# A change to a kernel

A Trainium2 kernel in raw Bass. Each change is traced through the code before it is run; then its result is given, and at the end why.

## The inputs

From the reference program:

~~~python
kernel_name = 'mk_prb_d4_jaxref_r8_e15e8f'
~~~

The reference program's inputs, by name, type and shape:

~~~text
L0_attn_x: float32 [4, 1024, 128]
L0_attn_ln_w: float32 [128]
L0_attn_ln_b: float32 [128]
L0_attn_f_inW: float32 [512, 128]
L0_attn_f_convW: float32 [256, 1, 4]
L0_attn_f_convb: float32 [256]
L0_attn_f_xprojW: float32 [40, 256]
L0_attn_f_dtW: float32 [256, 8]
L0_attn_f_dtb: float32 [256]
L0_attn_f_A_log: float32 [256, 16]
L0_attn_f_Dskip: float32 [256]
L0_attn_f_outW: float32 [128, 256]
L0_attn_b_inW: float32 [512, 128]
L0_attn_b_convW: float32 [256, 1, 4]
L0_attn_b_convb: float32 [256]
L0_attn_b_xprojW: float32 [40, 256]
L0_attn_b_dtW: float32 [256, 8]
L0_attn_b_dtb: float32 [256]
L0_attn_b_A_log: float32 [256, 16]
L0_attn_b_Dskip: float32 [256]
L0_attn_b_outW: float32 [128, 256]
L0_attn_proj_W: float32 [128, 256]
L0_attn_proj_b: float32 [128]
L0_ffn_gate_w: float32 [8, 128]
L0_ffn_gate_b: float32 [8]
L0_ffn_expert_w: float32 [8, 128, 128]
L0_ffn_expert_b: float32 [8, 128]
L1_attn_w_q: float32 [128]
L1_attn_w_k: float32 [128]
L1_attn_w_v: float32 [128]
L1_attn_w_o: float32 [128]
L1_ffn_w1: float32 [8, 512, 128]
L1_ffn_b1: float32 [8, 512]
L1_ffn_w2: float32 [8, 128, 512]
L1_ffn_b2: float32 [8, 128]
L2_attn_W_in: float32 [812, 128]
L2_attn_W_out: float32 [128, 256]
L2_attn_dt_bias: float32 [4]
L2_attn_B_bias: float32 [4, 128]
L2_attn_C_bias: float32 [4, 128]
L2_attn_B_norm_w: float32 [128]
L2_attn_C_norm_w: float32 [128]
L2_attn_D_param: float32 [4]
L2_ffn_weight: float32 [128, 128]
L2_ffn_alpha: float32 [1]
L2_ffn_bias: float32 [128]
L3_attn_W_qkv: float32 [128, 384]
L3_attn_b_qkv: float32 [384]
L3_attn_W_out: float32 [128, 128]
L3_attn_b_out: float32 [128]
L3_ffn_router_w: float32 [8, 128]
L3_ffn_w1: float32 [8, 512, 128]
L3_ffn_b1: float32 [8, 512]
L3_ffn_w2: float32 [8, 128, 512]
L3_ffn_b2: float32 [8, 128]
~~~

## The kernel

This version passes the check below. Parts that the changes do not touch are left out, as marked.

~~~python
import itertools
from contextlib import ExitStack
import numpy as np
import concourse.bass as bass
from concourse import mybir
from concourse.alu_op_type import AluOpType as ALU
ACT = mybir.ActivationFunctionType
F32 = mybir.dt.float32
BF16 = mybir.dt.bfloat16
AX_X = mybir.AxisListType.X
ds = bass.ds
P = 128
B, S, D = 4, 1024, 128
# ... lines 14 to 58 left out
    def done(self, ins, name):
        self.emitted.append(name)
        assert self.order[:len(self.emitted)] == self.emitted, (name, self.order[len(self.emitted) - 1])
        ins.then_inc(self.sem, 1)
    def close(self):
        assert self.emitted == self.order, self.order[len(self.emitted):]
class Kit:
# ... lines 66 to 68 left out
        self.nc, self.ctx, self.ins, self.out = nc, ctx, ins, out
# ... lines 70 to 72 left out
    def sem(self, name):
        return self.ctx.enter_context(self.nc.semaphore(name))
    def sb(self, name, shape, dt=F32, ctx=None):
        return (ctx or self.ctx).enter_context(self.nc.sbuf_tensor(name, shape, dt))
def when(eng, steps, name, *rounds):
    eng.wait_ge(steps.sem, steps.at(name, *rounds))
def hold(k, eng):
    eng.sem_inc(k.held, 1)
class Stream:
    def __init__(self, k, name, names, lead=2):
        self.names, self.lead = names, lead
        self.sem, self.next = k.sem(name), 0
    def seed(self, eng):
        eng.sem_inc(self.sem, self.lead * len(self.names))
    def at(self, name, n):
        return n * len(self.names) + (self.lead * len(self.names) + self.names.index(name) + 1)
    def done(self, ins, name):
        assert self.names[self.next] == name, (self.names[self.next], name)
        self.next = (self.next + 1) % len(self.names)
        ins.then_inc(self.sem, 1)
SMALL = 12
def load_stage(k):
    nc, ins = k.nc, k.ins
    k.x_tm = k.sb("x_tm", [P, NT, D])
# ... lines 97 to 99 left out
    k.ones = k.sb("ones", [P, P])
# ... lines 101 to 104 left out
    with nc.Block() as block:
        @block.sync
        def _(sp):
            x = ins["x"].rearrange("b (j p) d -> p (b j) d", p=P)
            for g, loaded in enumerate(k.s_x):
                sp.dma_start(k.x_tm[:, g * 4:g * 4 + 4, :], x[:, g * 4:g * 4 + 4, :]).then_inc(loaded, 16)
# ... lines 111 to 131 left out
def norm_stage(k, tag, src, keep=None, loads=None):
    nc = k.nc
    with ExitStack() as ctx:
        stats = k.sb(f"{tag}_stats", [P, NT, 6], ctx=ctx)
        tmp = k.sb(f"{tag}_tmp", [P, 6, NT], ctx=ctx)
        xn = k.sb(f"{tag}_xn", [P, 2, 4, D], ctx=ctx)
# ... lines 138 to 221 left out
    def done(self, ins, name, i):
        self.count += 1
        assert self.count == self.at(name, i), (name, i)
        ins.then_inc(self.sem, 1)
def mamba_weights(k, ctx, E):
    ins = k.ins
    sb = lambda x, shape, dt=F32: k.sb("m_" + x, shape, dt, ctx=ctx)
    W = {"inz": sb("inw_z", [P, 2, DI]), "wk": E["wk"],
# ... lines 230 to 241 left out
        E[name] = flat3(W["hC"][:, 1])[:, at:at + size]
# ... lines 243 to 264 left out
    nc, ins = k.nc, k.ins
    with ExitStack() as ctx:
        sb = lambda x, shape, dt=F32: k.sb("f0_" + x, shape, dt, ctx=ctx)
# ... lines 268 to 422 left out
def mamba_stage(k, pad, W, E):
    nc, ins = k.nc, k.ins
    with ExitStack() as ctx:
        sb = lambda x, shape, dt=F32: k.sb("m_" + x, shape, dt, ctx=ctx)
# ... lines 427 to 476 left out
        with nc.Block() as block:
            @block.sync
            def _(sp):
# ... lines 480 to 483 left out
                for n in range(NST):
# ... lines 485 to 489 left out
                    sp.dma_start(rowB[:, n % 4, :], bc[i, s, chunk(i, x)].partition_broadcast(P)).then_inc(s_B[n % 4], 16)
# ... lines 491 to 495 left out
                    sp.dma_start(rowC[:, n % 4, :], bc[i, NS + s, chunk(i, x)].partition_broadcast(P)).then_inc(s_C[n % 4], 16)
# ... lines 497 to 610 left out
            def _(act):
                act.activation(An[:], An[:], ACT.Exp).then_inc(setup_act, 1)
                act.wait_ge(setup_pe, 1)
                act.copy(wc[:].rearrange("p d c n -> p (d c n)"), ps[:, bankP, :]).then_inc(setup_act, 1)
                def inputs(i, c):
                    d = ITEMS[i][0]
                    for t in range(NT_S):
# ... lines 618 to 621 left out
                        A_PREP.done(act.activation(u[:, i % 2, c, t * CH:t * CH + CH], ps[:, bankP + 1 - t, :], ACT.Silu,
                                                   bias=col[:, d, 0, c:c + 1]), f"u{c}{t}", i)
# ... lines 624 to 630 left out
                def step_parts(i, c):
                    d = ITEMS[i][0]
                    for t in range(NT_S):
# ... lines 634 to 640 left out
                        A_PREP.done(act.activation(delta[:, i % 2, c, cols], ps[:, bankP + 1 - t, :], ACT.Relu,
                                                   bias=col[:, d, 1, c:c + 1]), f"relu{c}{t}", i)
                        A_PREP.done(act.activation(soft[:, c, cols], ps[:, bankP + 1 - t, :], ACT.Abs,
                                                   bias=col[:, d, 1, c:c + 1]), f"abs{c}{t}", i)
# ... lines 645 to 715 left out
            def _(pool):
# ... lines 717 to 723 left out
                def product(n):
# ... lines 725 to 730 left out
                    pool.tensor_tensor(dBx[:, n % NBUF], du[:, i % 2, :, chunk(i, x)],
                                       rowB[:, n % 4, :].unsqueeze(1).to_broadcast([P, HALF, CH]), ALU.mult).then_inc(dbx, 1)
# ... lines 733 to 755 left out
            def _(dve):
# ... lines 757 to 802 left out
                def weigh(n):
# ... lines 804 to 807 left out
                    dve.tensor_tensor(hC[:, n % NBUF], h[:, n % NBUF],
                                      ps[:, bankC, :].unsqueeze(1).to_broadcast([P, HALF, CH]), ALU.mult).then_inc(hc_dve, 1)
# ... lines 810 to 849 left out
def moe0_weights(k, ctx):
    ins = k.ins
    sb = lambda x, shape, dt=F32: k.sb("e0_" + x, shape, dt, ctx=ctx)
    E = {"wk": sb("conv_w", [P, 2, CONV, DI]), "eb": sb("expert_b", [P, NE]), "projb": sb("proj_b", [P, 1]),
# ... lines 854 to 859 left out
def moe0_stage(k, E, loads):
    nc = k.nc
    with ExitStack() as ctx:
        sb = lambda x, shape, dt=F32: k.sb("e0_" + x, shape, dt, ctx=ctx)
# ... lines 864 to 885 left out
        with nc.Block() as block:
# ... lines 887 to 923 left out
            def _(dve):
# ... lines 925 to 937 left out
                def residual(i):
# ... lines 939 to 941 left out
                    for j in range(i * 4, i * 4 + 4):
                        bn = dve.bn_stats(stats[:, j, :], k.x_tm[:, j, :])
                    V.done(bn, f"bn{i}")
                def statistics(h):
# ... lines 946 to 949 left out
                    V.done(dve.tensor_tensor(tmp[:, 1, at], me, mo, ALU.subtract), f"diff{h}")
# ... lines 951 to 961 left out
                V.done(dve.tensor_tensor(col[:], E["eb"][:], scale[:], ALU.mult), "bias")
# ... lines 963 to 971 left out
                for g in range(HP2, parts):
                    when(dve, T, f"tr{g - 4}")
                    for t in range(4):
                        j = g * 4 + t
                        w = dve.tensor_scalar(rows[:, g % 4, t, :], k.x_tm[:, j, :], mean[:, j:j + 1], rstd[:, j:j + 1],
                                              ALU.subtract, ALU.mult)
                    V.done(w, f"w{g}")
            @block.scalar
            def _(act):
                def relu(i, e):
# ... lines 982 to 985 left out
                    A.done(act.activation(r[:, n % 4, :], k.ps[:, n % 4, :], ACT.Relu, scale=scale[:, e:e + 1],
                                          bias=col[:, e:e + 1]), f"relu{i}{e}")
                def deviation(h):
                    at = slice(h * half, h * half + half)
                    when(act, V, f"var{h}")
                    A.done(act.activation(tmp[:, 5, at], tmp[:, 4, at], ACT.Sqrt, bias=k.eps), f"std{h}")
# ... lines 992 to 994 left out
                when(act, V, "bias")
# ... lines 996 to 1006 left out
            def _(pool):
                when(pool, V, "rstd0")
                for g in range(HP2):
                    for t in range(4):
                        j = g * 4 + t
                        w = pool.tensor_scalar(rows[:, g % 4, t, :], k.x_tm[:, j, :], mean[:, j:j + 1], rstd[:, j:j + 1],
                                               ALU.subtract, ALU.mult)
# ... lines 1014 to 1016 left out
HEADS, HD = 16, D // 16
# ... lines 1018 to 1043 left out
def layer1_weights(k, ctx):
    ins = k.ins
    sb = lambda x, shape, dt=F32: k.sb("l1_" + x, shape, dt, ctx=ctx)
    W = {"w": sb("w", [P, 4]), "head": sb("head", [P, P]), "w1": sb("w1", [P, NE, DFF]),
         "w2": sb("w2", [P, NE, FT, D]), "b1": sb("b1", [P, NE, FT]), "b2": sb("b2", [P, NE, D])}
    W["small"], W["expert"] = k.sem("l1_small"), [k.sem(f"l1_expert{e}") for e in range(NE)]
    def loads(sp):
# ... lines 1051 to 1054 left out
        for e, loaded in enumerate(W["expert"]):
            sp.dma_start(W["w1"][:, e, :], ins["L1f_w1T"][:, e, :]).then_inc(loaded, 16)
            sp.dma_start(W["w2"][:, e], ins["L1f_w2T"][:, e]).then_inc(loaded, 16)
            if e == 1:
                sp.dma_start(W["b2"][:], ins["L1f_b2"].partition_broadcast(P)).then_inc(W["small"], 16)
        sp.wait_ge(W["small"], 64)
    return W, loads
def layer1_stage(k, W, loads):
    nc = k.nc
    with ExitStack() as ctx:
        sb = lambda x, shape, dt=F32: k.sb("l1_" + x, shape, dt, ctx=ctx)
# ... lines 1066 to 1083 left out
        V = Steps(k, "dve", ["diff", "ste", "qk", "head", *[f"p{q}" for q in range(ahead)]] + [
            name for q, (i, n, m) in enumerate(order) for name in
            [f"p{q + ahead}"] * (q + ahead < NPAIR) + [f"bias{q - 1}"] * (1 <= q <= NE)
# ... lines 1087 to 1093 left out
        done = lambda q: [f"sign%d%d" % completed(q)] if completed(q) else []
# ... lines 1095 to 1103 left out
        with nc.Block() as block:
            block.sync(loads)
            @block.vector
            def _(dve):
# ... lines 1108 to 1110 left out
                def deviations(i):
# ... lines 1112 to 1115 left out
                    V.done(dve.tensor_tensor(tmp[:, 1, at], me, mo, ALU.subtract), f"diff{i}")
# ... lines 1117 to 1133 left out
                def bias(e):
                    x = k.x_tm[:].rearrange("p (b e) d -> p b e d", b=B)[:, :, e, :]
                    V.done(dve.tensor_tensor(x, x, W["b2"][:, e:e + 1, :].to_broadcast([P, B, D]), ALU.add), f"bias{e}")
                def add(e):
                    when(dve, V, f"bias{e}")
                    when(dve, T, f"attended{e}0")
                    x = k.x_tm[:].rearrange("p (b e) d -> p b e d", b=B)[:, :, e, :]
# ... lines 1141 to 1143 left out
                    for b in range(B):
                        bn = dve.bn_stats(stats[:, e, b, :], k.x_tm[:, b * NE + e, :])
                    V.done(bn, f"bn{e}")
                def through(i, n):
                    a = acc[:, n, i, :]
                    when(dve, A, f"sign{i}{n}")
                    V.done(dve.tensor_tensor(a, a, o[:, i, n, :], ALU.subtract), f"f{i}{n}")
# ... lines 1151 to 1155 left out
                V.done(dve.tensor_tensor(sg[:], sg[:], W["w"][:], ALU.subtract), "diff")
# ... lines 1157 to 1165 left out
                for q, (i, n, m) in enumerate(order):
                    if q + ahead < NPAIR:
                        product(q + ahead)
                    if 1 <= q <= NE:
                        bias(q - 1)
# ... lines 1171 to 1197 left out
                for e in late:
                    when(dve, T, f"tr{e - 4}")
                    for b in range(B):
                        w = dve.tensor_scalar(rows[:, e % 4, b, :], k.x_tm[:, b * NE + e, :], mean[:, e, b:b + 1],
                                              rstd[:, e, b:b + 1], ALU.subtract, ALU.mult)
# ... lines 1203 to 1256 left out
            def _(act):
                def gelu(e, f):
# ... lines 1259 to 1261 left out
                    A.done(act.activation(h[:, e % NHID, f, :], k.ps[:, bank_h + f % 2, :], ACT.Gelu,
                                          bias=W["b1"][:, e, f:f + 1]), f"gelu{e}{f}")
# ... lines 1264 to 1273 left out
                def deviation(i):
                    at = slice(i * PER_HALF, i * PER_HALF + PER_HALF)
                    when(act, V, f"var{i}")
                    A.done(act.activation(tmp[:, 5, at], tmp[:, 4, at], ACT.Sqrt, bias=k.eps), f"std{i}")
# ... lines 1278 to 1282 left out
                for e in early:
                    for b in range(B):
                        w = act.activation(rows[:, e, b, :], k.x_tm[:, b * NE + e, :], ACT.Identity, scale=rstd[:, e, b:b + 1],
                                           bias=shift[:, e, b:b + 1])
# ... lines 1287 to 1293 left out
            def _(pool):
                for i in range(HALVES):
                    for n in range(B - 1):
                        a = acc[:, n, i, :]
                        when(pool, A, f"sign{i}{n}")
                        G.done(pool.tensor_tensor(a, a, o[:, i, n, :], ALU.subtract), f"f{i}{n}")
# ... lines 1300 to 1302 left out
                        G.done(pool.tensor_tensor(a, a, sg[:, 3:4].to_broadcast([P, CH]), ALU.mult), f"h{i}{n}")
# ... lines 1304 to 1307 left out
NANG = 32
Z0, X0, B0, SM0 = 0, DI2, 2 * DI2, 2 * DI2 + 2 * P
NSM = 3 * H2 + NANG
CPB = S // P
# ... lines 1312 to 1316 left out
def mamba3_gates_stage(k, L):
    nc = k.nc
    with ExitStack() as ctx:
        sb = lambda x, shape, dt=F32: k.sb("g2_" + x, shape, dt, ctx=ctx)
# ... lines 1321 to 1323 left out
        ang, turn = (sb(x, [P, CPB, B, H2 * NANG]) for x in ("ang", "turn"))
# ... lines 1325 to 1327 left out
        wt, nw, keep = L["ternary"], L["norm_w"], L["keep"]
        winT = L["winT"]
        groups, pairs = NT // 4, CPB // 2
# ... lines 1331 to 1336 left out
        T = Steps(k, "pe", ["wsum", *of("x")[:early], *(f"sm{n}" for n in range(4)), *of("x")[early:2 * early],
                            *(f"z{n}" for n in range(2 * NCH)), "cum", "end", "shift", *of("x")[2 * early:],
                            *(f"th{c}" for c in range(CPB))])
        V = Steps(k, "dve", ["delta", *of("ss", "rs", "bcn")[:3 * early], "pre", "preA", "relu", "nabs",
                             "pos", "neg", "tern", "weff", "winD", "sp", "u1", "u1b", "corr",
                             *(f"ang{c}" for c in range(CPB)),
# ... lines 1343 to 1345 left out
        G = Steps(k, "pool", ["qz", *of("bcw")[:early], *(f"run{c}" for c in range(2, CPB)), *of("bcw")[early:], "cend"])
# ... lines 1347 to 1353 left out
        with nc.Block() as block:
# ... lines 1355 to 1359 left out
            def _(pe):
# ... lines 1361 to 1371 left out
                T.done(pe.matmul(k.ps[:, 7, 0:1], k.ones[:], wsum[:, 0:1], start=True, stop=True), "wsum")
# ... lines 1373 to 1393 left out
                T.done(pe.matmul(k.ps[:, 5, 0:NT * H2], k.ones[:], flat(L["adt"][:]), start=True, stop=True), "end")
# ... lines 1395 to 1401 left out
                for c in range(CPB):
# ... lines 1403 to 1411 left out
                    if c == 1:
                        mm = pe.matmul(o, k.ones[:], ang[:, 0], start=False, stop=True)
                    if c >= 2:
                        when(pe, G, f"run{c}")
                        mm = pe.matmul(o, k.ones[:], turn[:, c], start=False, stop=True)
                    T.done(mm, f"th{c}")
            @block.scalar
            def _(act):
# ... lines 1420 to 1424 left out
                def deviation(u):
                    when(act, V, f"ss{u}")
                    A.done(act.activation(ssq[:, u * 8:u * 8 + 8], ssq[:, u * 8:u * 8 + 8], ACT.Sqrt, scale=1.0 / P,
                                          bias=k.eps), f"std{u}")
                A.done(act.activation(neg[:], wt[:], ACT.Abs, accum_out=wsum[:, 0:1]), "wabs")
# ... lines 1430 to 1437 left out
                A.done(act.activation(t2[:], t2[:], ACT.Exp), "exp")
                when(act, A, "exp")
                A.done(act.activation(t3[:], t2[:], ACT.Ln, bias=k.one), "ln")
                A.done(act.activation(lam[:], sm[:, :, 2 * H2:3 * H2], ACT.Exp, scale=-1.0), "etrap")
# ... lines 1442 to 1448 left out
                A.done(act.activation(L["cend"][:], small(k.ps[:, 5, 0:NT * H2]), ACT.Exp), "eend")
                when(act, V, "wb")
                A.done(act.activation(L["wb"][:], L["wb"][:], ACT.Exp), "ewb")
# ... lines 1452 to 1455 left out
                for n in range(pairs):
# ... lines 1457 to 1461 left out
                    A.done(act.activation(at(L["cos"]), turn[:, 2 * n:2 * n + 2], ACT.Sin, scale=-1.0, bias=k.halfpi),
                           f"cos{n}")
            @block.vector
            def _(dve):
# ... lines 1466 to 1468 left out
                def normalize(u):
# ... lines 1470 to 1474 left out
                    V.done(dve.tensor_tensor(eight(flat(L["bc"][:, u * 4:u * 4 + 4, :])), eight(half(u)),
                                             ssq[:, u * 8:u * 8 + 8].unsqueeze(2).to_broadcast([P, 8, P]), ALU.mult),
# ... lines 1477 to 1482 left out
                step(dve.tensor_tensor(pre[:, 0], sm[:, :, 0:H2], L["dt_bias"][:].unsqueeze(1).to_broadcast([P, NT, H2]),
# ... lines 1484 to 1488 left out
                step(dve.tensor_scalar(neg[:], wt[:], -1.0, wsum[:, 1:2], ALU.mult, ALU.is_gt), "pos")
                step(dve.tensor_scalar(wt[:], wt[:], wsum[:, 1:2], None, ALU.is_gt), "neg")
                step(dve.tensor_tensor(wt[:], wt[:], neg[:], ALU.subtract), "tern")
                step(dve.tensor_scalar(L["weff"][:], wt[:], L["alpha"][:], None, ALU.mult), "weff")
                step(dve.tensor_tensor(L["winD"][:], winT[:, X0:B0].rearrange("p (h n) -> p h n", h=H2),
                                       L["D"][:].unsqueeze(2).to_broadcast([P, H2, HP]), ALU.mult), "winD")
# ... lines 1495 to 1497 left out
                step(dve.scalar_tensor_tensor(out=flat(t3[:]), in0=flat(t3[:]), scalar=-1.0, in1=flat(t2[:]),
                                              op0=ALU.add, op1=ALU.subtract), "u1b")
                step(dve.tensor_tensor(t1[:], t1[:], t3[:], ALU.subtract), "corr")
                dt = t1[:, 0]
                for c in range(CPB):
                    pick = lambda x: x.rearrange("p (b c) n -> p b c n", b=B)[:, :, c]
                    V.done(dve.tensor_tensor(ang[:, c].rearrange("p b (h a) -> p b h a", h=H2),
                                             pick(sm[:, :, 3 * H2:]).unsqueeze(2).to_broadcast([P, B, H2, NANG]),
                                             pick(dt).unsqueeze(3).to_broadcast([P, B, H2, NANG]), ALU.mult), f"ang{c}")
# ... lines 1507 to 1521 left out
                step(dve.tensor_tensor(L["wb"][:], small(k.ps[:, 5, 0:NT * H2]), L["cum"][:], ALU.subtract), "wb")
# ... lines 1523 to 1528 left out
                for n in range(pairs):
# ... lines 1530 to 1533 left out
                    if n == 0:
                        when(dve, G, f"run{CPB - 1}")
# ... lines 1536 to 1542 left out
            def _(pool):
                def weigh(u):
                    when(pool, V, f"bcn{u}")
                    part = L["bc"][:, u * 4:u * 4 + 4, :]
                    G.done(pool.tensor_tensor(part, part, flat(nw[:]).unsqueeze(1).to_broadcast([P, 4, 2 * P]), ALU.mult),
                           f"bcw{u}")
                G.done(pool.memset(q[:, NT:, :], 0.0), "qz")
                for u in range(early):
                    weigh(u)
                for c in range(2, CPB):
                    when(pool, V, f"ang{c - 1}")
                    if c > 2:
# ... lines 1555 to 1560 stand in the diff
                G.done(pool.tensor_tensor(L["cend"][:], L["cend"][:], keep[:], ALU.mult), "cend")
        for s in (A, T, V, G):
            s.close()
def mamba3_chunks_stage(k, L):
    nc = k.nc
    with ExitStack() as ctx:
        sb = lambda x, shape, dt=F32: k.sb("c2_" + x, shape, dt, ctx=ctx)
        xs, xns = sb("x", [P, 2, DI2]), sb("xn", [P, 2, P])
        ta = sb("triu_adt", [P, H2, P])
        bch = sb("bch", [P, 2, 2, H2, P])
        pa, pb, pc, pd = (sb(f"rope{i}", [P, 2, H2, NANG]) for i in range(4))
        wt = sb("wt", [P, 2, H2, P])
        bw = sb("bw", [P, 2, H2, P])
        bF, cF, cFe = sb("bF", [P, H2, P]), sb("cF", [P, H2, P]), sb("cFe", [P, 2, H2, P])
        ebc, arg, E = sb("ebc", [P, 2, H2, P]), sb("arg", [P, H2, P]), sb("E", [P, 2, H2, P])
# ... lines 1576 to 1583 stand in the diff
        BV = Stream(k, "b_dve", ["g", "H", "x"])
        BG = Stream(k, "b_pool", ["Ht"])
        zero = k.sem("s_H_zero")
        trB, trC, cum, st, yb, xb, outb, stateb = range(8)
        def pipeline(step, eng):
            step(0, None, None, 0)
            step(1, 0, None, 1)
            for n in range(2):
                step(n + 2, n + 1, n, n)
            with eng.Fori(1, NT // 2 - 1) as i:
                for u in range(2):
                    step(i * 2 + (u + 2), i * 2 + (u + 1), i * 2 + u, u)
            step(None, NT - 1, NT - 2, 0)
            step(None, None, NT - 1, 1)
        with nc.Block() as block:
            @block.vector
            def _(dve):
                for stream in (RV, SV, BV):
                    stream.seed(dve)
                dve.memset(H[:], 0.0).then_inc(zero, 1)
                def accept(c):
                    when(dve, BT, "out", c)
                    x = k.x_tm[:, ds(c, 1), :].rearrange("p a n -> p (a n)")
                    BV.done(dve.tensor_tensor(x, x, k.ps[:, outb, 0:D], ALU.add), "x")
                def rotate(c, u, done):
                    when(dve, ST, "trC", c - 2)
                    when(dve, SG, "bw", c - 2)
                    src = L["bc"][:, ds(c, 1), :].rearrange("p a (r n) -> p (a r) n", r=2)
                    RV.done(dve.tensor_tensor(bch[:, u], src.unsqueeze(2).to_broadcast([P, 2, H2, P]), L["hbias"][:],
                                              ALU.add), "bch")
                    when(dve, RV, "bch", c)
                    v1, v2 = bch[:, u, :, :, 0:NANG], bch[:, u, :, :, NANG:2 * NANG]
                    cos = L["cos"][:, ds(c, 1), :].rearrange("p a (h n) -> p a h n", h=H2).to_broadcast([P, 2, H2, NANG])
                    sin = L["sin"][:, ds(c, 1), :].rearrange("p a (h n) -> p a h n", h=H2).to_broadcast([P, 2, H2, NANG])
                    dve.tensor_tensor(pa[:], v1, cos, ALU.mult)
# ... lines 1619 to 1630 stand in the diff
                                                     op0=ALU.subtract, op1=ALU.add)
                    RV.done(a, "arg")
                def step(r, s, b, u):
                    done = None if b is None or isinstance(b, int) and b == 0 else b - 1
                    if r is not None:
                        rotate(r, u, done)
# ... lines 1637 to 1647 stand in the diff
                        BV.done(dve.tensor_tensor(g[:, u], y, L["zs"][:, :, ds(b * P, P)], ALU.mult), "g")
                        when(dve, BT, "state", b)
                        when(dve, BG, "Ht", b)
                        BV.done(dve.tensor_tensor(H[:], Ht[:], k.ps[:, stateb, 0:DI2].rearrange("p (h n) -> p h n", h=H2),
# ... lines 1652 to 1662 stand in the diff
            def _(pool):
                for stream in (RG, SG, BG):
                    stream.seed(pool)
                full = [P, H2, P]
                def step(r, s, b, u):
                    wide = lambda x, c: x[:, ds(c, 1), :].rearrange("p a h -> p (a h)").unsqueeze(2).to_broadcast(full)
                    if b is not None:
                        when(pool, BV, "H", b - 1)
                        hold(k, pool)
# ... lines 1672 to 1678 stand in the diff
                        cos = L["cos"][:, ds(r, 1), :].rearrange("p a (h n) -> p a h n", h=H2).to_broadcast([P, 2, H2, NANG])
# ... lines 1680 to 1686 stand in the diff
                        when(pool, RV, "n1", s)
                        when(pool, RG, "n2", s)
                        when(pool, BT, "state", s - 2)
                        hold(k, pool)
                        SG.done(pool.tensor_tensor(bw[:, 1 - u], bch[:, 1 - u, 0], wide(L["wb"], s), ALU.mult), "bw")
                pool.wait_ge(zero, 1)
                pipeline(step, pool)
            @block.scalar
            def _(act):
                for stream in (RA, SA):
                    stream.seed(act)
                def step(r, s, b, u):
                    if r is not None:
                        when(act, RT, "cum", r - 1)
                        for hd in range(H2):
                            t = act.activation(ta[:, hd, :], k.triu[:], ACT.Copy, scale=L["adt"][:, ds(r, 1), hd])
                        RA.done(t, "ta")
# ... lines 1704 to 1709 stand in the diff
                                               scale=L["v"][:, ds(s, 1), hd], bias=L["wdiag"][:, ds(s, 1), hd])
                        SA.done(t, "wt")
                    if r is not None:
                        when(act, RT, "cum", r)
                        when(act, SV, "cFe", r - 2)
                        RA.done(act.activation(flat(ebc[:, u]), k.ps[:, cum, :], ACT.Exp), "ebc")
                    if s is not None:
                        when(act, ST, "trB", s)
                        when(act, ST, "st", s - 1)
                        SA.done(act.copy(flat(bF[:]), k.ps[:, trB, :]), "bF")
                        when(act, ST, "trC", s)
# ... lines 1721 to 1730 stand in the diff
                for stream in (RT, ST, BT):
                    stream.seed(pe)
                def step(r, s, b, u):
                    if r is not None:
                        when(pe, RA, "ta", r)
                        when(pe, RV, "arg", r - 1)
                        RT.done(pe.matmul(k.ps[:, cum, :], k.ones[:], flat(ta[:]), start=True, stop=True), "cum")
                    if s is not None:
                        when(pe, SA, "xn", s)
                        when(pe, RV, "n1", s)
                        when(pe, RG, "n2", s)
                        ST.done(pe.matmul(k.ps[:, xb, 0:DI2], xns[:, 1 - u, :], L["winT"][:, X0:B0], start=True, stop=True),
                                "x")
                        for q, (bank, name) in enumerate(((trB, "trB"), (trC, "trC"))):
                            for hd in range(H2):
                                t = pe.transpose(k.ps[:, bank, hd * P:hd * P + P], bch[:, 1 - u, q, hd, :], k.ident[:])
                            ST.done(t, name)
                    if b is not None:
                        when(pe, SV, "M", b)
                        when(pe, SA, "x", b)
                        when(pe, BV, "H", b - 1)
                        for hd in range(H2):
                            o = k.ps[HP * (hd % 2):HP * (hd % 2) + HP, yb, (hd // 2) * P:(hd // 2) * P + P]
                            x = xs[:, u, hd * HP:hd * HP + HP]
                            if hd % 2 == 0:
                                pe.matmul(k.ps[:, yb, hd // 2 * P:hd // 2 * P + P], flat(L["winD"][:, hd:hd + 2, :]),
                                          xns[:, u, :], start=True, stop=False, skip_group_check=True)
                            pe.matmul(o, x, M[:, u, hd, :], start=False, stop=False, skip_group_check=True)
                            t = pe.matmul(o, H[:, hd, :], cFe[:, u, hd, :], start=False, stop=True, skip_group_check=True)
                        BT.done(t, "y")
                        when(pe, SG, "bw", b)
                        for hd in range(H2):
                            t = pe.matmul(k.ps[:, stateb, hd * HP:hd * HP + HP], bw[:, u, hd, :],
                                          xs[:, u, hd * HP:hd * HP + HP], start=True, stop=True)
                        BT.done(t, "state")
                    if s is not None:
                        when(pe, SA, "cF", s)
                        when(pe, SV, "Q", s - 1)
                        for hd in range(H2):
                            t = pe.matmul(k.ps[:, st, hd * P:hd * P + P], bF[:, hd, :], cF[:, hd, :], start=True, stop=True)
                        ST.done(t, "st")
# ... lines 1772 to 1779 stand in the diff
                        BT.done(t, "out")
                pe.wait_ge(zero, 1)
                pipeline(step, pe)
def layer2_weights(k, ctx):
# ... lines 1784 to 1790 stand in the diff
    def weights(sp):
        loads = [(L["winT"][:], ins["L2a_winT"]), (L["ternary"][:], ins["L2f_weightT"]),
                 (L["woutT"][:], ins["L2a_woutT"].rearrange("(c p) n -> p c n", p=P)),
                 (L["shift"][:], ins["shift"]), (L["corner"][:], ins["corner"]),
                 (L["maskneg"][:], ins["maskneg"]), (L["strict"][:], ins["strict"]),
                 (L["dt_bias"][:], ins["L2a_dt_bias"].partition_broadcast(P)),
                 (L["D"][:], ins["L2a_D_param"].partition_broadcast(P)),
                 (L["norm_w"][:], ins["L2a_norm_w"].partition_broadcast(P)),
# ... lines 1799 to 1805 stand in the diff
    return L, weights
def layer2(k, L):
    with ExitStack() as ctx:
        sb = lambda x, shape, dt=F32: k.sb("l2_" + x, shape, dt, ctx=ctx)
        L.update({x: sb(x, [P, NT, H2]) for x in ("adt", "cum", "wdiag", "v", "wb", "cend")})
        L.update(weff=sb("weff", [P, D]), winD=sb("winD", [P, H2, HP]), zs=sb("zs", [P, 2, TOK]), bc=sb("bc", [P, NT, 2 * P]),
                 sin=sb("sin", [P, NT, H2 * NANG]), cos=sb("cos", [P, NT, H2 * NANG]))
        mamba3_gates_stage(k, L)
        mamba3_chunks_stage(k, L)
GH = 4
NG = HEADS // GH
NI = B * NG
# ... lines 1818 to 1868 left out
def turned_out(s, g):
# ... lines 1870 to 1872 left out
    if bb is not None and g in (4, 5) and (bb, g) != (B - 1, 4):
        yield bb, g - 4
def projected_out(s, g):
# ... lines 1876 to 1878 left out
    if bb is not None and g in (8, 9) and (bb, g) != (B - 1, 8):
# ... lines 1880 to 1935 left out
def attn3_stage(k, R):
    nc, ins = k.nc, k.ins
    with ExitStack() as ctx:
        sb = lambda x, shape, dt=F32: k.sb("a3_" + x, shape, dt, ctx=ctx)
# ... lines 1940 to 1963 left out
        late = R["xn"][:, 0:2 * QT, :].rearrange("p t d -> p (t d)").rearrange("p (n s) -> p n s", n=2)
# ... lines 1965 to 1975 left out
        got = [x[:, n * 16:n * 16 + 16, :] for x in (R["xn"], free) for n in range(2)]
# ... lines 1977 to 2006 left out
        wide8 = lambda x: x.unsqueeze(2).to_broadcast([P, NT, NE])
# ... lines 2008 to 2025 left out
        with nc.Block() as block:
            @block.sync
            def _(sp):
                def store(b, first=0, landed=s_st):
                    for c, M in enumerate((AH, AM, AL)):
                        for n, x in enumerate("qk"):
                            sp.wait_ge(M.sem, M.at(x, b))
                            sp.dma_start(R["qk"][n, b * NG + first:b * NG + NG, c].rearrange("g d h s -> g (d h) s"),
                                         part_of[n][first * P // NG:, c, :]).then_inc(landed[n], 16)
                def store_first():
                    for c, M in enumerate((AH, AM, AL)):
                        for n, x in enumerate("qk"):
                            sp.wait_ge(M.sem, M.at(x, 0))
# ... lines 2039 to 2041 left out
                sp.dma_start(seg, ins["segments"].partition_broadcast(P)).then_inc(s_seg, 16)
# ... lines 2043 to 2046 left out
                for dst, src in ((bo[:], ins["L3a_bout"].partition_broadcast(P)), (wo[:], ins["L3a_wout"])):
                    sp.dma_start(dst, src).then_inc(s_o, 16)
                def stacks(c):
# ... lines 2050 to 2060 left out
                    for r in range(2):
                        for row, w in RUNS:
# ... lines 2063 to 2068 left out
                            sp.dma_start(ks[u][rows].rearrange("p h s -> p (h s)"),
                                         kk.unsqueeze(0).to_broadcast([w, HD, 2 * S])).then_inc(s_qk[u], 16)
# ... lines 2071 to 2078 left out
                def load_tile(kt):
# ... lines 2080 to 2089 left out
                    sp.dma_start(b2[:, u, :], ins["L3f_b2"][ds(e, 1), :].rearrange("a d -> (a d)").partition_broadcast(P))\
# ... lines 2091 to 2117 left out
                for n in range(B):
                    for u in range(2):
# ... lines 2120 to 2122 left out
                        sp.dma_start(out[:, n, 4 * u:4 * u + 4, :], k.x_tm[:, n * 8 + 4 * u:n * 8 + 4 * u + 4, :])\
# ... lines 2124 to 2134 left out
            def _(pe):
# ... lines 2136 to 2156 left out
                def count():
# ... lines 2158 to 2161 left out
                    pe.matmul(k.ps[:, bank + 1, :], k.ones[:], all_hot, start=True, stop=True).then_inc(s_done, 1)
# ... lines 2163 to 2214 left out
                def sums(c, g):
# ... lines 2216 to 2225 left out
                    for hd in range(GH):
                        mm = pe.matmul(k.ps[32 * hd:32 * hd + HD + 1, bankO, CH - w:CH], R["v"][:, c, kt, hd, :],
                                       pT[:, g % 3, hd, 0:w], start=kt == 0, stop=kt * P >= TILES[g][0] * CH,
# ... lines 2229 to 2275 left out
                def turn_normed(i):
# ... lines 2277 to 2280 left out
                    for t in range(4):
                        mm = pe.transpose(k.ps[:, tbank(n), t * P:t * P + P], R["xn"][:, 4 * i + t, :], k.ident[:])
# ... lines 2283 to 2343 left out
            def _(act):
                def project(b, part):
                    f = whole(b)
                    if part < 2:
                        n, x = part, "qk"[part]
                        for t in range(2):
# ... lines 2350 to 2355 left out
                            act.activation(f[:, n, t * CH:t * CH + CH], k.ps[:, tbank(u), :], ACT.Identity,
                                           bias=bcol[:, n:n + 1], scale=(float(HD) ** -0.5, 1.0)[n]).then_inc(t_read, 1)
# ... lines 2358 to 2376 left out
                def exps(c, g):
                    w = WIDTH[g]
                    for i, (r, es) in enumerate(TU[g]):
# ... lines 2380 to 2383 left out
                        hd = 2 * r + es[0]
                        dst = pT[:, g % 3, hd:hd + len(es), 0:w]
                        src = k.ps[:, tbank(n), 0:len(es) * w].rearrange("p (h q) -> p h q", q=w)
                        act.activation(dst, src, ACT.Exp).then_inc(t_read, 1)
                def gelu(kt, x):
# ... lines 2389 to 2392 left out
                    for f in range(HALF_F):
                        ff = x * HALF_F + f
                        a = act.activation(h[:, kt % 4, ff, :], k.ps[:, tbank(n), f * NSLOT:(f + 1) * NSLOT],
                                           ACT.Gelu_apprx_tanh, bias=b1[:, kt % 4, ff:ff + 1])
                    a.then_inc(t_read, 1)
                def deviation(n):
                    when(act, VN, f"var{n}")
                    tiles = slice(0, 8) if n == 0 else slice(8, NT)
                    act.activation(ntmp[:, 5, tiles], ntmp[:, 4, tiles], ACT.Sqrt, bias=k.eps).then_inc(deviations, 1)
                def normalize(i):
                    when(act, VN, "shift0")
                    for j in range(4 * i, 4 * i + 4):
                        a = act.activation(R["xn"][:, j, :], k.x_tm[:, j, :], ACT.Identity, scale=rstd[:, j:j + 1],
                                           bias=shift[:, j:j + 1])
# ... lines 2407 to 2428 left out
                act.activation(pr, pr, ACT.Exp).then_inc(router_exp, 1)
# ... lines 2430 to 2478 left out
                        one = dve.tensor_scalar(R["xn"][:, j, :], k.x_tm[:, j, :], rstd[:, j:j + 1], shift[:, j:j + 1],
                                                ALU.mult, ALU.add)
# ... lines 2481 to 2678 left out
            def _(pool):
# ... lines 2680 to 2687 left out
                for n in range(B):
                    x = k.x_tm[:, n * 8:n * 8 + 8, :]
                    pool.tensor_tensor(x, x, bo[:].unsqueeze(1).to_broadcast([P, 8, D]), ALU.add).then_inc(biased, 1)
# ... lines 2691 to 2718 left out
                def scatter(times):
                    for n in itertools.islice(scattering, times):
                        pool.indirect_dma_start(R["rows"], bass.IndirectOffsetOnAxis(ap=R["slot"][:, n:n + 1], axis=0),
                                                R["xn"][:, n % NT, :], None).then_inc(R["scattered"], 16)
# ... lines 2723 to 2751 left out
        sb = lambda x, shape, dt=F32: k.sb("l3_" + x, shape, dt, ctx=ctx)
# ... lines 2753 to 2759 left out
        ins, s_w = k.ins, k.sem("l3_weights")
# ... lines 2761 to 2768 left out
        R.update(loads=weights, loaded=s_w, n_loads=len(loads))
# ... lines 2770 to 2821 left out
        E, rest = moe0_weights(k, outer)
# ... lines 2823 to 2853 left out
    ins = {n: nc.dram_tensor(f"in_{n}", a.shape, mybir.dt.from_np(a.dtype), kind="ExternalInput").ap()
           for n, a in arrays.items()}
# ... lines 2856 to 2859 left out
~~~

## The check

Each version is built for the chip and then run in the instruction-level simulator with its race detector on. The run must end, and the outputs must be finite and agree with the reference within bounds. A version can fail by a data race, a semaphore race, a deadlock, NaN or inf, wrong values, a read of memory that it has not written, or a refusal by the build. The simulator fills memory that was never written with NaN and refuses most reads of bytes that still belong to an earlier tile.

## Change 1, to the kernel above

~~~diff
--- before.py
+++ after.py
@@ -1555,6 +1555,9 @@
                         when(pool, G, f"run{c - 1}")
                     G.done(pool.tensor_tensor(turn[:, c], ang[:, 0] if c == 2 else turn[:, c - 1],
                                               ang[:, c - 1], ALU.add), f"run{c}")
+                for n in range(B):
+                    x = k.x_tm[:, n * CPB:n * CPB + CPB, :]
+                    pool.tensor_tensor(x, x, L["bias"][:].unsqueeze(1).to_broadcast([P, CPB, D]), ALU.add)
                 for u in range(early, groups):
                     weigh(u)
                 when(pool, A, "eend")
@@ -1576,8 +1579,8 @@
         M = sb("M", [P, 2, H2, P])
         H, Ht = sb("H", [P, H2, HP]), sb("Ht", [P, H2, HP])
         g = sb("g", [P, 2, 2, P])
-        RV, SV = Stream(k, "rope_dve", ["bch", "ab", "n1", "arg"]), Stream(k, "score_dve", ["cFe", "Q", "M"])
-        RA, SA = Stream(k, "rope_act", ["ta", "ebc", "E"]), Stream(k, "score_act", ["xn", "wt", "bF", "cF", "x"])
+        RV, SV = Stream(k, "rope_dve", ["bch", "ab", "arg", "n1"]), Stream(k, "score_dve", ["Q", "M", "cFe"])
+        RA, SA = Stream(k, "rope_act", ["ta", "ebc"]), Stream(k, "score_act", ["xn", "E", "wt", "bF", "cF", "x"])
         RG, SG = Stream(k, "rope_pool", ["cd", "n2"]), Stream(k, "score_pool", ["bw"])
         RT, ST = Stream(k, "rope_pe", ["cum"]), Stream(k, "score_pe", ["x", "trB", "trC", "st"])
         BT = Stream(k, "b_pe", ["y", "state", "out"])
@@ -1619,12 +1622,14 @@
                     RV.done(dve.tensor_tensor(pb[:], v2, sin, ALU.mult), "ab")
                     if done is not None:
                         accept(done)
+                def first_half(c, u):
                     when(dve, RG, "cd", c)
                     when(dve, RV, "ab", c)
-                    RV.done(dve.tensor_tensor(v1, pa[:], pb[:], ALU.subtract), "n1")
+                    RV.done(dve.tensor_tensor(bch[:, u, :, :, 0:NANG], pa[:], pb[:], ALU.subtract), "n1")
                 def argument(c, u):
                     when(dve, RA, "ebc", c)
                     when(dve, RT, "cum", c)
+                    when(dve, SA, "E", c - 1)
                     for hd in range(H2):
                         a = dve.scalar_tensor_tensor(out=arg[:, hd, :], in0=k.ps[:, cum, hd * P:hd * P + P],
                                                      scalar=L["cum"][:, ds(c, 1), hd], in1=L["maskneg"][:],
@@ -1637,11 +1642,6 @@
                         argument(r, u)
                     elif done is not None:
                         accept(done)
-                    if s is not None:
-                        when(dve, SA, "cF", s)
-                        when(dve, RA, "ebc", s)
-                        when(dve, BT, "y", s - 2)
-                        SV.done(dve.tensor_tensor(cFe[:, 1 - u], cF[:], ebc[:, 1 - u], ALU.mult), "cFe")
                     if b is not None:
                         when(dve, BT, "y", b)
                         y = k.ps[:, yb, 0:2 * P].rearrange("p (a n) -> p a n", a=2)
@@ -1652,11 +1652,18 @@
                                                   ALU.add), "H")
                     if s is not None:
                         when(dve, ST, "st", s)
-                        when(dve, RA, "E", s)
+                        when(dve, SA, "E", s)
+                        when(dve, BT, "y", s - 2)
                         SV.done(dve.tensor_tensor(flat(M[:, 1 - u]), k.ps[:, st, :], flat(E[:, 1 - u]), ALU.mult), "Q")
+                    if r is not None:
+                        first_half(r, u)
+                    if s is not None:
                         when(dve, SV, "Q", s)
                         when(dve, SA, "wt", s)
                         SV.done(dve.tensor_tensor(M[:, 1 - u], M[:, 1 - u], wt[:, 1 - u], ALU.mult), "M")
+                        when(dve, SA, "cF", s)
+                        when(dve, RA, "ebc", s)
+                        SV.done(dve.tensor_tensor(cFe[:, 1 - u], cF[:], ebc[:, 1 - u], ALU.mult), "cFe")
                 pipeline(step, dve)
                 accept(NT - 1)
             @block.gpsimd
@@ -1672,7 +1679,7 @@
                         ce = L["cend"][:, ds(b, 1), :].rearrange("p a h -> p (a h)").unsqueeze(2).to_broadcast([P, H2, HP])
                         BG.done(pool.tensor_tensor(Ht[:], H[:], ce, ALU.mult), "Ht")
                     if r is not None:
-                        when(pool, RV, "bch", r)
+                        when(pool, RV, "ab", r)
                         when(pool, RG, "n2", r - 1)
                         hold(k, pool)
                         v1, v2 = bch[:, u, :, :, 0:NANG], bch[:, u, :, :, NANG:2 * NANG]
@@ -1680,7 +1687,6 @@
                         sin = L["sin"][:, ds(r, 1), :].rearrange("p a (h n) -> p a h n", h=H2).to_broadcast([P, 2, H2, NANG])
                         pool.tensor_tensor(pc[:], v1, sin, ALU.mult)
                         RG.done(pool.tensor_tensor(pd[:], v2, cos, ALU.mult), "cd")
-                        when(pool, RV, "ab", r)
                         when(pool, RG, "cd", r)
                         RG.done(pool.tensor_tensor(v2, pc[:], pd[:], ALU.add), "n2")
                     if s is not None:
@@ -1704,6 +1710,9 @@
                     if s is not None:
                         when(act, BT, "out", s - 2)
                         SA.done(act.copy(xns[:, 1 - u, :], k.xnT[:, ds(s * P, P)]), "xn")
+                        when(act, RV, "arg", s)
+                        when(act, SV, "Q", s - 2)
+                        SA.done(act.activation(E[:, 1 - u], arg[:], ACT.Exp), "E")
                         when(act, SV, "M", s - 2)
                         for hd in range(H2):
                             t = act.activation(wt[:, 1 - u, hd, :], L["strict"][:], ACT.Identity,
@@ -1721,10 +1730,6 @@
                         when(act, SV, "cFe", s - 1)
                         SA.done(act.copy(flat(cF[:]), k.ps[:, trC, :]), "cF")
                         SA.done(act.copy(xs[:, 1 - u, :], k.ps[:, xb, 0:DI2]), "x")
-                    if r is not None:
-                        when(act, RV, "arg", r)
-                        when(act, SV, "Q", r - 2)
-                        RA.done(act.activation(E[:, u], arg[:], ACT.Exp), "E")
                 pipeline(step, act)
             @block.tensor
             def _(pe):
@@ -1772,8 +1777,7 @@
                     if b is not None:
                         o = k.ps[:, outb, 0:D]
                         when(pe, BV, "x", b - 1)
-                        pe.matmul(o, k.ones[0:1, :], L["bias"][:], start=True, stop=False)
-                        pe.matmul(o, xns[:, u, :], L["weff"][:], start=False, stop=False)
+                        pe.matmul(o, xns[:, u, :], L["weff"][:], start=True, stop=False)
                         when(pe, BV, "g", b)
                         for q in range(2):
                             t = pe.matmul(o, g[:, u, q, :], L["woutT"][:, q, :], start=False, stop=q == 1)
@@ -1784,7 +1788,7 @@
     ins, s_w = k.ins, k.sem("s_g2_weights")
     sb = lambda x, shape, dt=F32: k.sb("l2_" + x, shape, dt, ctx=ctx)
     L = {"winT": sb("winT", [P, SM0 + NSM]), "woutT": sb("woutT", [P, 2, D]), "hbias": sb("hbias", [P, 2, H2, P]),
-         "bias": sb("bias", [1, D]), "maskneg": sb("maskneg", [P, P]), "strict": sb("strict", [P, P]),
+         "bias": sb("bias", [P, D]), "maskneg": sb("maskneg", [P, P]), "strict": sb("strict", [P, P]),
          "ternary": sb("ternary", [P, P]), "shift": sb("shift", [P, P]), "corner": sb("corner", [P, P]),
          "dt_bias": sb("dt_bias", [P, H2]), "D": sb("D", [P, H2]), "norm_w": sb("norm_w", [P, 2, P]),
          "keep": sb("keep", [P, NT, H2]), "alpha": sb("alpha", [P, 1])}
@@ -1799,7 +1803,7 @@
                  (L["hbias"][:], ins["L2a_head_bias"].partition_broadcast(P)),
                  (L["keep"][:], ins["keep"].partition_broadcast(P)),
                  (L["alpha"][:], ins["L2f_alpha"].partition_broadcast(P)),
-                 (L["bias"][:], ins["L2f_bias"].rearrange("(a n) -> a n", a=1))]
+                 (L["bias"][:], ins["L2f_bias"].partition_broadcast(P))]
         for dst, src in loads:
             sp.dma_start(dst, src).then_inc(s_w, 16)
         sp.wait_ge(s_w, 16 * len(loads))
~~~

### Trace

1. Hunks in order.
 - Gates, pool: four unsignalled `tensor_tensor` adds of `L["bias"]` into `k.x_tm`.
 - Streams: RV becomes bch, ab, arg, n1; SV becomes Q, M, cFe; RA loses E; SA gains E after xn.
 - DVE rotate: n1 moves into `first_half`; `argument` gains a wait on SA E(c-1).
 - DVE step: the cFe block leaves its early place. Q waits on SA E and on y(s-2). `first_half(r)` follows Q, and cFe follows M.
 - Pool rope: the wait on ab moves ahead of pc/pd, replacing bch.
 - Act: `E[:, 1-u]` for s follows xn, and the old E for r goes.
 - PE: the bias matmul on `outb` goes, and the weff matmul gets `start=True`.
 - Weights: bias becomes `[P, D]`, loaded by broadcast.

2. Does the pool add have legal operands and ordered bytes? `x` is [P, 8, D] and the bias broadcasts to [P, CPB, D] with CPB = 8. Both are SBUF, so GpSimd may use them. The bias is written in the same `loads` list as `norm_w`, which pool's `weigh` already reads in this block; `sp.wait_ge(s_w, 16 * len(loads))` still counts every entry. Where that loader sits is left out. The printed lines of the gates stage use `x_tm` nowhere else, and `accept` comes in the next Block. The add has no same-engine reader, since `weigh` touches `L["bc"]`. Nothing printed goes wrong here.

3. Does the `outb` group still start properly? The first matmul is `xns[:, u, :]` with `start=True`, followed by two woutT matmuls, the last with stop. The removed term is a row of ones times the bias, i.e. the bias in every token row, and the pool add supplies it. The values match. A [1, D] tile already reserves its bytes on all partitions, so space is unchanged.

4. Do emissions follow the stream lists? DVE emits bch, ab in rotate, arg in `argument`, then n1: RV agrees. Q, M, cFe: SV agrees. Act emits ta, ebc on RA and xn, E, wt, bF, cF, x on SA: both agree. The builder's assertion in `done` is met, and BV remains x between H and g as before.

5. Single-buffered `arg`: E(s) reads it and arg(s+1) overwrites it. `when(dve, SA, "E", c - 1)` orders that. For c = 0 the value is -6 + 12 + 2 = 8, below the seed 12. For c = 1 it is 14, met by E(0). E(s) waits for arg(s) and Q(s-2), so both the read and the overwrite of `E[:, 1-u]` are ordered.

6. Is there a cycle? Take the step r=2, s=1, b=0. Act: ta(2) needs cum(1); E(1) needs arg(1), from the previous DVE step; wt(1) needs only a seeded value; ebc(2) needs cum(2) and cFe(0), again from the previous DVE step. DVE arg(2) needs ebc(2), cum(2), E(1). PE cum(2) needs ta(2), arg(1). PE's transposes need n1(1), from the previous step. y(0) needs M(0), x(0), H(-1). st(1) needs cF(1), Q(0); cF(1) needs trC(1), cFe(0). Q(1) then runs, then `first_half(2)` after pool's cd(2). A middle trip shifts all indices by the same amount. In the last, b = 15 or 31 alike, only y, g, H, state and out remain. No cycle appears.

7. Rope buffers: rotate(c+1) overwrites pa only after waiting on bch(c+1), which is later in RV than n1(c). `first_half` waits on cd(c) before overwriting v1, and on ab(c). Pool waits on ab(r) before n2 overwrites v2, so pb's read is finished; ab also follows bch. These are closed.

8. Write-after-read on `M` and `cFe`: y(s-2) read both halves `1-u`. `when(dve, BT, "y", s - 2)` now stands before Q(s), ahead of both writes. `cF` is protected by act's `when(act, SV, "cFe", s - 1)`, and ebc by cFe(r-2). These hold.

9. Read-after-write on `cFe` in PE. Who assures cFe(b) before `pe.matmul(o, H[:, hd, :], cFe[:, u, hd, :], ...)`? The only SV wait before it is `when(pe, SV, "M", b)`. In the old list cFe preceded Q and M, so M implied it. Now `at("M", b)` = 3b + 6 + 2 = 3b + 8, while cFe(b) brings the value to 3b + 9. For b = 0 PE passes at 8, and cFe(0) is signalled at 9.

10. Could another PE wait imply cFe(b)? Before y(b), PE has waited for:
 - RA ta(b+2), whose act predecessors include cF(b), x(b) and the wait cum(b+1). cF(b) waited only for cFe(b-1).
 - RV arg(b+1), issued early in the DVE step that issues cFe(b) last.
 - SA xn(b+1), behind out(b-1).
 - RV n1(b+1), emitted by `first_half` before M(b) in that same DVE step, so before cFe(b).
 - RG n2(b+1), which needs ab(b+1).
 - SA x(b) and BV H(b-1), both without cFe(b); H(b-1) precedes Q(b).
 Act's wait that does cover cFe(b), before ebc(b+2), stands after ta(b+2) and xn(b+1), and PE does not wait for ebc. PE's waits for cF(b+1) and Q(b) come after y(b). No path from cFe(b) to y(b) exists.

11. DVE starts cFe(b) after M(b), behind waits already met by cF(b) and ebc(b). Its 512-element product overlaps PE's winD and M matmuls, and PE reads `cFe[:, u]` while DVE may still be writing it. At b = 0 and b = 1 the half of `cFe` was never written before; later trips would read the values of b-2. All of these are consequences of the unordered pair.

12. Remaining place: bw(s) still waits for n1(s), n2(s), and the transposes do too; these are sound.

13. Weighing: the bias move, the E move and the rope reorder are ordered. The unordered pair cFe write on DVE against the PE read arises at every b, starting with b = 0, on every schedule; a never-written read depends on timing. The race detector is expected to report the data race on `cFe`.

Verdict before the run: it fails with a data race (chance of passing: 4 in 100).

### Result

The version failed with a data race.

~~~text
RaceCondition: Single-core race (core 0)
READ(c2_cFe) without proper synchronization with prior op WRITE(c2_cFe) which is DVE instruction #1287, but this READ is only synchronized with DVE instructions through #1286.
Prior Instruction I-11230 : DVE TensorTensor wait:S[rope_act]>=6 out=[dt.float32@c2_cFe_set:[[1024, 128], [1, 512]]] in=[dt.float32@c2_cF_set:[[512, 128], [1, 512]], dt.float32@c2_ebc_set:[[1024, 128], [1, 512]]] op=AluOpType.mult  update:S[score_dve]++1
Current Instruction I-12132 :  PE Matmult out=[dt.float32@ps_set+2048:[[4096, 64], [1, 128]]] in=[dt.float32@c2_cFe_set:[[1024, 128], [1, 128]], dt.float32@c2_H_set:[[256, 128], [1, 64]]] start_tensor_calc=False stop_tensor_calc=True tile_size=(128, 64) tile_position=(0, 0) 
~~~

## Trying a fix

Steps 9 and 10 found this fault. Prior write #1287, waiting for rope_act>=6 (ebc(0)), is cFe(0); PE's read at ps+2048 (bank yb) is y(0), ordered only through #1286, M(0). PE must wait for cFe(b), value 3b + 9, which also covers M(b).

~~~diff
--- before.py
+++ after.py
@@ -1752,5 +1752,5 @@
                             ST.done(t, name)
                     if b is not None:
-                        when(pe, SV, "M", b)
+                        when(pe, SV, "cFe", b)
                         when(pe, SA, "x", b)
                         when(pe, BV, "H", b - 1)
~~~

SV now emits Q, M, cFe, so waiting for cFe(b) covers both operands that y(b) reads from DVE. DVE emits cFe(b) in the step before and needs only cF(b) and ebc(b), neither of which needs y(b), so no cycle arises. Counts and space stay unchanged. The remaining risk is a fault hidden behind the race, such as the unsignalled pool bias adds meeting a left-out line; the printed orderings otherwise close. Chance of passing: 91 in 100.

The patched version passed the check.

The run confirms in the simulator that waiting for cFe(b) closes the race without a deadlock; the patched version was not run on a chip. It is a cure that keeps the change whole. It gives up the overlap of the cFe write with PE's winD and M matmuls; a wait before the H matmul would keep part of it. "read at ps+2048" names the output. "needs only cF(b) and ebc(b)" omits the DVE order behind Q(b), `first_half` and M(b). "both operands that y(b) reads from DVE" leaves out `H`, which DVE also writes; `when(pe, BV, "H", b - 1)` covers it for b >= 1, and `pe.wait_ge(zero, 1)` for b = 0.

## Why change 1 failed

The deciding rule comes from the code's counts and from the Trainium skill's architecture overview: engines run in parallel and synchronize only through semaphores.

In the passing kernel the list was `["cFe", "Q", "M"]`: cFe(b) = 3b + 7 and M(b) = 3b + 9, so the wait on M covered cFe.

A chip is exposed as well: PE could read stale or half-written cFe, depending on timing (not run).

The trace in hindsight. The forecast before the run of change 1 was right. Step 9 decided it, and step 10 ruled out the other paths.

Step 9's "The only SV wait before it" holds within one trip. PE's previous trip also waits for M(b-1) = 3b + 5 and Q(b-1) = 3b + 4, both too low to cover cFe(b).

Step 6's "b = 15 or 31 alike" leaves two values for the last trip. It is b = NT - 1 = 31, since `pick` splits the NT chunks into B × CPB = 4 × 8. Its "only y, g, H, state and out remain" omits Ht and the x add.

Step 2 leaned on the left-out loader. The patched version keeps the bias move and the reorders of E and the rope and passes, so in the simulator the doubts of steps 2 to 8 are settled for all of them together, though no hunk was run alone.

To carry over. When names in a cumulative semaphore stream are reordered, recompute each wait's value and list what it used to cover implicitly; a name moved behind the awaited one needs a wait that reaches it, directly or through another engine's waits, before each access that relied on the old order.
